# A change to a kernel

A Trainium2 kernel in raw Bass. Each change is traced through the code before it is run; then its result is given, and at the end why.

## The inputs

From the reference program:

~~~python
kernel_name = 'mk_early_fusion_d1_tok_img512_r4_732556'
~~~

The reference program's inputs, by name, type and shape:

~~~text
x: float32 [16, 2, 104, 104]
txt: float32 [16, 512, 128]
L0_tok_gamma: float32 [10, 104, 104]
L0_tok_beta: float32 [10, 104, 104]
L0_tok_W: float32 [128, 10, 8, 8]
L0_tok_b: float32 [128]
L0_attn_log_decay: float32 [128]
L0_attn_mix_w: float32 [128, 128]
L0_attn_mix_b: float32 [128]
L0_ffn_Wg: float32 [128, 8]
L0_ffn_Wgu: float32 [8, 128, 512]
L0_ffn_bgu: float32 [8, 512]
L0_ffn_Wd: float32 [8, 256, 128]
L0_ffn_bd: float32 [8, 128]
~~~

## The kernel

This version passes the check below. Parts that the changes do not touch are left out, as marked.

~~~python
from contextlib import ExitStack
import concourse.bass as bass
from concourse import mybir
F32 = mybir.dt.float32
F32R = mybir.dt.float32r
U32 = mybir.dt.uint32
I32 = mybir.dt.int32
ALU = mybir.AluOpType
ACT = mybir.ActivationFunctionType
AXX = mybir.AxisListType.X
P = 128
D = 128
# ... lines 13 to 25 left out
E = 8
HID = 256
HT = HID // P
W4 = 4
# ... lines 30 to 34 left out
SLOT = 256
SUB = SLOT // P
# ... lines 37 to 53 left out
QUAD = 4
GROUP_POS = max(b - a for a, b in GROUPS) * W4 * 2
def tile_group(k):
    return next(g for g in range(len(GROUPS)) if k < TILE0[g + 1])
def table_at(k):
    g = tile_group(k)
    return g * 2 * QUAD * -(-KMAX // QUAD) + k - TILE0[g]
def first_of_group(k):
    return k in TILE0
def last_of_group(k):
    return k + 1 in TILE0
C_ID, C_AVG, C_IOTA, C_EXP = 0, 128, 128 + PI, 128 + PI + E
C_LOW = C_EXP + 2 * (NA + NB)
C_W = C_LOW + 2
NXG = [(0, 4), (4, 4), (8, 4), (12, 1)]
STEPS = [(g, nx0, w) for g in range(G) for nx0, w in NXG]
KG = len(NXG)
# ... lines 71 to 78 stand in the diff
AT = dict(text_load=(5, 8), text_stats=(4, 3), text_var=(4, 4), norm1=(4, 5), z_norm=(4, 14),
          z_T=(3, 11), text_decay=(3, 12), text_sums=(3, 13), text_y=(2, 0),
          mix=(2, 5), mixed=(2, 6), mixed_stats=(2, 7), mixed_var=(2, 8), norm2=(2, 9), x_norm=(2, 12),
          x_T=(1, 2), x_keep=(1, 3), logits=(1, 6), keep_logits=(1, 9), top_value=(1, 11), top_index=(1, 14),
          gate_exp=(1, 15), routing=(1, 15), rank=(0, 1), place=(0, 2), weights=(0, 3))
TEXT_STEPS = ("text_load", "text_stats", "text_var", "norm1", "z_norm", "z_T", "text_decay", "text_sums", "text_y")
SCATTER_SLOTS = (3, 4, 6, 7, 8, 11, 12, 13)
TABLE_SLOT, PAD_SLOT, RESULT_SLOT = 4, 6, 10
def due(step, i, s):
    lead, slot = AT[step]
    return s == slot and (IMG_CHUNKS if step in TEXT_STEPS else 0) <= i + lead < CHUNKS
def chunk_of(step, i):
    return i + AT[step][0]
TILE_FROM = [b * SLOTS + 1 for a, b in GROUPS]
TILE_TO = TILE_FROM[1:] + [TILE_FROM[-1] + 2 * KT[-1]]
GATHER_LAG = 6
GATHER_FROM = [b + GATHER_LAG for b in TILE_TO]
# ... lines 96 to 100 left out
NW = 5
NYB = 4
# ... lines 103 to 112 left out
UNITS_AT = by_slot([p for g in range(len(GROUPS)) for p in spread(
    [(k, t) for k in range(TILE0[g], TILE0[g + 1]) for t in range(HT)], TILE_FROM[g], TILE_TO[g])])
# ... lines 115 to 120 left out
assert max(STORES_AT) < ITERS * SLOTS, max(STORES_AT)
def units(i, s):
    return UNITS_AT.get(i * SLOTS + s, [])
def opens(i, s):
    return OPENS_AT.get(i * SLOTS + s, [])
def gathers(i, s):
    return GATHERS_AT.get(i * SLOTS + s, [])
def combines(i, s):
    return COMBINES_AT.get(i * SLOTS + s, [])
def stores(i, s):
    return STORES_AT.get(i * SLOTS + s, [])
def needed(spans, n):
    last = min(n * W4 + W4, G * NY) - 1
    return 1 + next(i for i, (g, nx0, w) in enumerate(spans) if g * NY + nx0 <= last < g * NY + nx0 + w)
def wait(eng, sem, value):
    if value > 0:
        eng.wait_ge(sem, value)
# ... lines 138 to 144 stand in the diff
        def sb(name, shape, dt=F32):
            return ctx.enter_context(nc.sbuf_tensor(name, shape, dt))
        def bank(name):
            return ctx.enter_context(nc.psum_tensor(name, [P, 512], F32))
        def sem(name):
            return ctx.enter_context(nc.semaphore(name))
        cst = sb("cst", [P, C_W])
        ident = cst[:, C_ID:C_ID + P]
        avg = cst[0:PI, C_AVG:C_AVG + PI]
        iota = cst[:, C_IOTA:C_IOTA + E]
# ... lines 155 to 162 stand in the diff
        tile_i = sb("tile_i", [1, KMAX + TILES], I32)
        tile_f = sb("tile_f", [1, KMAX + TILES])
        tri_r = sb("tri_r", [P, P], F32R)
        ones_r = sb("ones_r", [P, P], F32R)
        wtokT = sb("wtokT", [P, NSRC * D])
        mixT = sb("mixT", [P, D])
        tokb_col = sb("tokb_col", [P, 1])
        pow_s = sb("pow_s", [P, NA * NB])
        pow_t = sb("pow_t", [P, NA * NB])
        one = sb("one", [P, 1])
        nhalf = sb("nhalf", [P, W4])
        euler = sb("euler", [P, W4])
        gbT = sb("gbT", [P, NSRC * NY * 2 * NY])
        h_img = sb("h_img", [P, G * NY * D])
        wtok = h_img[:, 0:NSRC * D]
        mixw = h_img[:, NSRC * D:(NSRC + 1) * D]
        bgu_rows = h_img[0:4 * E, (NSRC + 1) * D:(NSRC + 2) * D]
# ... lines 180 to 188 left out
        gbraw = [part(8 * ROWS), h_img[:, 2 * ROWS:4 * ROWS]]
        top[0] -= 8 * ROWS
        xgT = [part(NSRC * W4 * PI) for _ in range(2)]
        bias_e = xgT[1][:, 0:NY * PI]
        zs_i = part(GB * T_IMG)
        cum_i = part(GB * T_IMG)
        top[0] = 0
        y_img = part(G * NY * PI)
        top[0] = 6 * ROWS
        xrow = [part(SUB * D) for _ in range(NX)]
        xT = [part(SLOT) for _ in range(2)]
        sil = [part(SLOT) for _ in range(3)]
        hid = [part(SLOT) for _ in range(4)]
        yrow = [part(SUB * D) for _ in range(NYB)]
        assert top[0] <= 16 * ROWS, top[0]
        top[0] = 16 * ROWS
# ... lines 205 to 214 stand in the diff
        dec = z_i[:, 4 * (NA + NB):4 * (NA + NB) + 4]
        xt = [sb(f"xt{i}", [P, W4 * D]) for i in range(NXT)]
        z = sb("z", [P, W4 * D])
        zs = sb("zs", [P, W4 * D])
        cum = sb("cum", [P, W4 * D])
        yT = sb("yT", [P, W4 * D])
        x2 = [sb(f"x2{i}", [P, W4 * D]) for i in range(NX2)]
        x2T = sb("x2T", [P, W4 * D])
        lg = sb("lg", [P, W4 * E])
        hit = sb("hit", [P, W4 * 2 * E])
        mask = sb("mask", [P, W4 * E], F32R)
        more = sb("more", [P, E])
        seen = [sb(f"seen{i}", [P, E], F32R) for i in range(2)]
        rank = sb("rank", [P, W4 * E])
        spot = sb("spot", [P, W4 * 2 * E])
        pos = sb("pos", [P, CHUNKS * W4 * 2], I32)
# ... lines 231 to 242 left out
        zero_rows = sb("zero_rows", [P, SUB * D])
# ... lines 244 to 272 left out
        dn_ps = [bank("dn0"), bank("dn1")]
        tr_ps = bank("tr")
        mx_ps = bank("mx")
        quad = gu_ps + [xT_ps, dn_ps[1]]
        avg_ps = tr_ps
        beta_ps = dn_ps[0]
        beta_banks = [quad[2], quad[3], tr_ps, mx_ps]
        conv_ps = [dn_ps[0], mx_ps]
        N = {}
        for name in ("const ldec vecs rows wtok wmix bgu wgate gb gx0 gx1 gx2 wall "
                     "setup index index_ok zero_ok pos_zero seen_zero spare pad_ok padded small gb_even gb_odd wT wT_out gbT gbT_out rows_hi rows_ok tri_ok ones_ok "
# ... lines 284 to 290 left out
                     "xTt_ok xs_ok gu_ok sil_ok h_ok dn_ok y_row_ok half_ok sum_ok").split():
            N[name] = sem("s_" + name)
        W = type("Sems", (), N)
        xrow_in = [sem(f"s_xrow_in{i}") for i in range(NX)]
        wts_in = [sem(f"s_wts_in{i}") for i in range(NW)]
        yrow_out = [sem(f"s_yrow_out{i}") for i in range(NYB)]
# ... lines 297 to 325 left out
        def stored_before(k):
            return 16 * (k // NYB + 1)
# ... lines 328 to 332 left out
        def _(sp):
# ... lines 334 to 342 left out
                        if t == 0:
                            sp.dma_start(xraw5[0:PI, 0, c, :, :].rearrange("p r w -> p (r w)"),
                                         img.rearrange("b (n r) w -> n b (r w)", r=PATCH)).then_inc(s, 16)
                            continue
                        body = img[:, HP:S - HP, :].rearrange("b (n r) w -> n b (r w)", r=PATCH)
                        if t == 1:
                            sp.dma_start(xraw5[0:PI - GB, 1, c, :, :].rearrange("p r w -> p (r w)"), body).then_inc(s, 16)
                            sp.dma_start(xraw5[PI - GB:PI, 1, c, 0:HP, :], img[:, S - HP:S, :]).then_inc(s, 16)
                        else:
                            sp.dma_start(xraw5[GB:PI, 2, c, :, :].rearrange("p r w -> p (r w)"), body).then_inc(s, 16)
                            sp.dma_start(xraw5[0:GB, 2, c, HP:PATCH, :], img[:, 0:HP, :]).then_inc(s, 16)
            for i, (k0, k1) in enumerate(((0, 8), (8, 10))):
                for v, p0 in ((gamma, 0), (beta, NY)):
                    sp.dma_start(gb4[i][p0:p0 + NY].rearrange("p k r w -> p k (r w)"),
                                 v[k0:k1].rearrange("k (n r) w -> n k (r w)", r=PATCH)).then_inc(W.gb, 16)
            load_images(0)
# ... lines 359 to 367 stand in the diff
                sp.dma_start(xt[b % NXT][:, :].rearrange("p (j d) -> p j d", j=W4),
                             txt[b, :, :].rearrange("(p j) d -> p j d", j=W4)).then_inc(xt_in[b % NXT], 16)
            load_images(1)
            sp.wait_ge(W.zero_ok, 1)
            for g in range(len(GROUPS)):
                sp.dma_start(xbuf[ROW0[g] + E * CAP[g]:ROW0[g + 1], :].rearrange("(e p s) d -> p e (s d)", e=E, s=SUB),
                             zero_rows[:, :].unsqueeze(1).to_broadcast([P, E, SUB * D])).then_inc(W.spare, 16)
            for n in range(IMG_CHUNKS, FIRST + AT["text_load"][0]):
                load_text(n)
            for j in range(HT):
# ... lines 378 to 390 stand in the diff
                g = tile_group(k)
                q = (k - TILE0[g]) % QUAD
                if q == 0:
                    m = min(QUAD, TILE0[g + 1] - k)
                    c = table_at(k)
                    for part_, top_ in ((0, E - 1), (QUAD * -(-KMAX // QUAD), ROW0[g + 1] - SLOT)):
                        known[part_ > 0] = nc.values_load_multi_w_load_instructions(
                            table[0:1, part_ + c:part_ + c + m], engines=[sp.engine], min_val=0 if part_ == 0 else ROW0[g],
                            max_val=top_, skip_runtime_bounds_check_because=inside)[1]
                return known[False][q], known[True][q]
            def pad(g):
                sp.wait_ge(W.pad_ok, g + 1)
                rows = nc.values_load_multi_w_load_instructions(
                    pad_row[0:1, g * E:(g + 1) * E], engines=[sp.engine], min_val=ROW0[g], max_val=ROW0[g] + E * CAP[g] - SLOT,
                    skip_runtime_bounds_check_because=inside)[1]
                for row in rows:
                    sp.dma_start(xbuf[bass.ds(row, SLOT), :].rearrange("(p s) d -> p s d", s=SUB),
                                 zero_rows[:, :].rearrange("p (s d) -> p s d", s=SUB)).then_inc(W.padded, 16)
            def load_tile(k):
                g = tile_group(k)
                if first_of_group(k):
                    sp.wait_ge(W.padded, 16 * E * (g + 1))
                    sp.wait_ge(W.spare, 16 * len(GROUPS))
                    sp.wait_ge(W.table_ok, g + 1)
                    for n in range(GROUPS[g][1] - NX2, GROUPS[g][1]):
                        sp.wait_ge(sent[n % NX2], sent_before(n))
                e, row = look_up(k)
# ... lines 418 to 427 stand in the diff
                g = tile_group(k)
                sp.dma_start(ybuf[g][(k - TILE0[g]) * SLOT:(k - TILE0[g] + 1) * SLOT, :].rearrange("(p s) d -> p s d", s=SUB),
                             yrow[k % NYB].rearrange("p (s d) -> p s d", s=SUB)).then_inc(yrow_out[k % NYB], 16)
            def store_out(n):
                b = n % NG
                sp.wait_ge(W.sum_ok, n + 1)
                if n >= IMG_CHUNKS:
                    sp.dma_start(out[n - IMG_CHUNKS, T_IMG:T, :].rearrange("(p j) d -> p j d", j=W4),
                                 gat[b][:, 0:W4 * D].rearrange("p (j d) -> p j d", j=W4)).then_inc(gat_out[b], 16)
                    return
                for j in range(width(n)):
                    g, nx = divmod(n * W4 + j, NY)
                    dst = out[g * GB:(g + 1) * GB, 0:T_IMG, :].rearrange("b (y q) d -> q y b d", q=NY)[nx]
                    sp.dma_start(dst, gat[b][0:PI, j * D:(j + 1) * D]).then_inc(gat_out[b], 16)
            for i in range(FIRST, ITERS):
                for s in range(SLOTS):
                    for k, t in units(i, s):
                        if t == 0:
                            if not any(first_of_group(m) for m in range(k + 1, k + AHEAD + 1)):
                                load_tile(k + AHEAD)
                        else:
                            if k >= 2 and not any(first_of_group(m) for m in range(k - 1, k + 1)):
                                store_tile(k - 2)
                            if last_of_group(k):
# ... lines 452 to 466 left out
        def _(pe):
            def mm(o, l, r, a, z_):
                return nc.tensor.matmul(o, l, r, start=a, stop=z_)
# ... lines 470 to 478 left out
            gbanks = [quad[2], quad[3], tr_ps, mx_ps, dn_ps[0]]
# ... lines 480 to 488 left out
            for j in range(NSRC):
                last = mm(beta_ps[:, 0:T_IMG], wtokT[:, j * D:(j + 1) * D], gbT4[:, j, :, NY:2 * NY], j == 0, j == NSRC - 1)
            last.then_inc(W.beta_mm, 1)
            def image_mean(g):
                pe.wait_ge(W.im_aggr, g + 1)
                mm(avg_ps[0:PI, 0:1], avg, mvi[0:PI, 0:1], True, True).then_inc(W.im_mean, 1)
            def image_var(g):
                pe.wait_ge(W.im_sq, g + 1)
                mm(avg_ps[0:PI, 1:2], avg, ims[0:PI, 2:3], True, True).then_inc(W.im_var, 1)
# ... lines 498 to 522 left out
            def image_conv(s):
# ... lines 524 to 528 left out
                for i in range(w):
                    for j in range(NSRC):
                        last = mm(conv_ps[s % 2][0:PI, i * D:(i + 1) * D],
# ... lines 532 to 560 left out
            pe.wait_ge(W.rows_ok, 1)
# ... lines 562 to 564 left out
            def mix(n):
# ... lines 566 to 575 left out
                for j in range(width(n)):
                    lhs = yT[:, j:j + W4 * (P - 1) + 1:W4] if n >= IMG_CHUNKS else y_img[:, (n * W4 + j) * PI:(n * W4 + j + 1) * PI]
                    mm(mx_ps[0:p, j * D:(j + 1) * D], lhs, mixT[:, :], j == 0, False)
                w = width(n)
                mm(mx_ps[0:p, 0:w * D], ones_r[0:2, 0:p], mixb2[:, 0:w * D], False, True).then_inc(W.mix_ok, 1)
# ... lines 581 to 598 left out
            def logits(n):
                p = parts(n)
                pe.wait_ge(W.x2T_ok, n + 1)
                for j in range(width(n)):
                    last = mm(tr_ps[0:p, j * E:(j + 1) * E], x2T[:, j * p:(j + 1) * p], wg[:, :], True, True)
                last.then_inc(W.lg_ok, 1)
            def ranks(n):
# ... lines 606 to 609 left out
                ones = ones_r[0:p, 0:p]
                mask3 = mask[0:p, 0:w * E].rearrange("p (j e) -> p j e", e=E)
                o = mx_ps[0:p, 0:w * E]
                last = mm(o, tri_r[0:p, 0:p], mask[0:p, 0:w * E], True, False)
                for j in range(w - 1):
                    last = mm(mx_ps[0:p, (j + 1) * E:w * E].rearrange("p (j e) -> p j e", e=E), ones,
                              mask3[:, j:j + 1, :].to_broadcast([p, w - 1 - j, E]), False, first and j == w - 2)
                if not first:
                    pe.wait_ge(W.seen_ok, n)
                    last = mm(o.rearrange("p (j e) -> p j e", e=E), ones,
                              seen[n % 2][0:p, :].unsqueeze(1).to_broadcast([p, w, E]), False, True)
                last.then_inc(W.rank_ok, 1)
                if n + 1 == GROUPS[group_of(n)][1]:
                    pe.wait_ge(W.seen_ok, n + 1)
                    mm(mx_ps[0:p, 64:64 + E], ones, seen[(n + 1) % 2][0:p, :], True, True).then_inc(W.count_ok, 1)
            def tile_T(k):
                pe.wait_ge(xrow_in[k % NX], 16 * (k // NX + 1))
                wait(pe, W.xs_ok, k)
                for s in range(SUB):
                    last = nc.tensor.transpose(xT_ps[:, s * P:(s + 1) * P], xrow[k % NX][:, s * D:(s + 1) * D], ident)
                last.then_inc(W.xTt_ok, 1)
            def gate_up(k, t):
                q = k * HT + t
                if t == 0:
                    pe.wait_ge(wts_in[k % NW], 32 * (k // NW + 1))
                    pe.wait_ge(W.xs_ok, k + 1)
                wait(pe, W.h_ok, q - 2)
                for half in range(2):
                    c0 = half * HID + t * P
                    last = mm(gu_ps[q % 3][:, half * SLOT:(half + 1) * SLOT], wts[k % NW][:, c0:c0 + P], xT[k % 2], True, True)
                last.then_inc(W.gu_ok, 1)
            def down(k):
                pe.wait_ge(W.h_ok, (k + 1) * HT)
                wait(pe, W.y_row_ok, k - 1)
# ... lines 644 to 652 stand in the diff
                        if t == 0 and first_of_group(k):
                            tile_T(k)
                        if t == 0 and not last_of_group(k):
                            tile_T(k + 1)
                        gate_up(k, t)
                        if t == 1:
                            if not first_of_group(k):
                                down(k - 1)
                            if last_of_group(k):
                                down(k)
                    if due("rank", i, s):
                        ranks(chunk_of("rank", i))
                    if due("x_T", i, s):
                        x_T(chunk_of("x_T", i))
                    if due("mix", i, s):
                        mix(chunk_of("mix", i))
                    if due("logits", i, s):
# ... lines 670 to 673 left out
        def _(act):
            copy = nc.scalar.copy
            for dst, src, s in ((dec[:, 0:1], log_decay.rearrange("(p o) -> p o", o=1), W.ldec),
                                (wtok.rearrange("p (o n) -> p o n", o=1), tokW.rearrange("m (o k) -> m o k", o=1), W.wtok),
                                (mixw, mix_w, W.wmix),
                                (bgu_rows, bgu.rearrange("e (k q) -> (e k) q", q=P), W.bgu)):
                act.dma_start(dst, src).then_inc(s, 16)
            act.preload_act_table(ACT.Silu)
            act.wait_ge(W.wT, 1)
            copy(wtokT[:, 0:4 * D], quad[0][:, 0:4 * D]).then_inc(W.wT_out, 1)
            copy(wtokT[:, 4 * D:5 * D], quad[1][:, 0:D]).then_inc(W.wT_out, 1)
            copy(mixT[:, :], quad[1][:, D:2 * D]).then_inc(W.wT_out, 1)
            copy(bguT[:, :], quad[1][:, 2 * D:2 * D + 4 * E]).then_inc(W.wT_out, 1)
            gbanks = [quad[2], quad[3], tr_ps, mx_ps, dn_ps[0]]
            act.wait_ge(W.gb, 64)
            for j in range(1, NSRC, 2):
                copy(patch5[0:2 * NY, j, :, :, :], gb_of[j]).then_inc(W.gb_odd, 1)
# ... lines 691 to 698 stand in the diff
                    act.wait_ge(W.gbT, NSRC)
                else:
                    act.wait_ge(W.im_tr, KG * NSRC)
                for j in range(ACT_SOURCES[g], NSRC):
                    for dst, v in shifted(j):
                        last = nc.scalar.activation(dst, v, ACT.Identity, bias=ims[0:PI, 3:4], scale=ims[0:PI, 5:6])
                last.then_inc(W.im_pad_act, 1)
            act.wait_ge(W.beta_mm, 1)
            act.wait_ge(W.vecs, 16)
            nc.scalar.activation(bias_e.rearrange("p (q b) -> p q b", b=GB),
                                 beta_ps[:, 0:T_IMG].unsqueeze(2).to_broadcast([P, T_IMG, GB]),
                                 ACT.Identity, bias=tokb_col[:, 0:1]).then_inc(W.beta_out, 1)
            image_norm(0)
            act.wait_ge(W.beta_tr, 1)
            for k in range(4):
                w = min(4, NY - 4 * k)
                for g in range(G):
                    last = copy(h_tiles[:, 4 * k:4 * k + w, g, :], beta_banks[k][0:PI, 0:w * D].rearrange("p (x d) -> p x d", d=D))
# ... lines 717 to 744 left out
                    act.wait_ge(W.xT_ok, n - NX2 + 1)
                for j in range(width(n)):
                    last = nc.scalar.activation(x2[n % NX2][0:p, j * D:(j + 1) * D], h1_of(n)[0:p, j * D:(j + 1) * D], ACT.Identity,
                                                bias=sh2[0:p, j:j + 1], scale=rs2[0:p, j:j + 1])
                last.then_inc(W.x2_ok, 1)
            def x_keep(n):
                act.wait_ge(W.xT_ok, n + 1)
                wait(act, W.lg_ok, n)
                copy(x2T[:, 0:cols_of(n)], tr_ps[:, 0:cols_of(n)]).then_inc(W.x2T_ok, 1)
            def tile_keep(k):
                act.wait_ge(W.xTt_ok, k + 1)
                wait(act, W.gu_ok, (k - 1) * HT)
                copy(xT[k % 2], xT_ps[:, 0:SLOT]).then_inc(W.xs_ok, 1)
            def silu(k, t):
                q = k * HT + t
                act.wait_ge(W.gu_ok, q + 1)
# ... lines 761 to 785 stand in the diff
                        x_norm(chunk_of("x_norm", i))
                    if due("z_norm", i, s):
                        z_norm(chunk_of("z_norm", i))
        @block.gpsimd
        def _(pool):
            tt = nc.gpsimd.tensor_tensor
            nc.gpsimd.memset(euler[:, :], 2.718281828459045).then_inc(W.setup, 1)
            nc.gpsimd.memset(nhalf[:, :], -0.5).then_inc(W.setup, 1)
            nc.gpsimd.iota(after_i[:, :], [[1, P]], base=0, channel_multiplier=-1).then_inc(W.index, 1)
            for g in range(len(GROUPS)):
                nc.gpsimd.iota(off_i[:, g * E:(g + 1) * E], [[CAP[g], E]], base=ROW0[g], channel_multiplier=0).then_inc(W.index, 1)
                nc.gpsimd.iota(tile_i[:, KMAX + TILE0[g]:KMAX + TILE0[g + 1]], [[SLOT, KT[g]]], base=ROW0[g],
                               channel_multiplier=0).then_inc(W.index, 1)
            nc.gpsimd.iota(tile_i[:, 0:KMAX], [[1, KMAX]], base=0, channel_multiplier=0).then_inc(W.index, 1)
            pool.wait_ge(W.setup, 2)
            pool.wait_ge(W.dec1, 1)
            tt(dec[:, 2:3], euler[:, 0:1], dec[:, 1:2], ALU.pow).then_inc(W.dec2, 1)
            pool.wait_ge(W.powin, 1)
# ... lines 804 to 810 stand in the diff
            def decayed_image_sums(i):
                g, nx0, w = SUM_PARTS[i]
                nx1 = nx0 + w
                yv = y_img.rearrange("p (g x y b) -> p g x y b", x=NY, g=G, b=GB)[:, g, nx0:nx1]
                tt(yv, cum_i.rearrange("p (b y x) -> p x y b", b=GB, y=NY)[:, nx0:nx1],
                   pow_t[:, REV:REV + T_IMG].rearrange("p (o y x) -> p x y o", o=1, y=NY)[:, nx0:nx1]
                   .to_broadcast([P, w, NY, GB]), ALU.mult).then_inc(W.im_y, 1)
            rstd(ims[:, 5:6], ims[:, 4:5], 1, W.im_eps, W.im_rstd, 1, PI)
            tt(pows[:, NA + NB:], dec_b[:, NA + NB:], cst[:, C_EXP + NA + NB:C_EXP + 2 * (NA + NB)], ALU.pow).then_inc(W.pow_done, 1)
            for s in range(len(STEPS)):
                g, nx0, w = STEPS[s]
                if s == KG - 3:
                    rstd(ims[:, 5:6], ims[:, 4:5], 1, W.im_eps, W.im_rstd, 2, PI)
                if s == KG + 2:
                    pool.wait_ge(W.im_cum, 1)
                    pool.wait_ge(W.im_pad, G)
# ... lines 827 to 833 left out
                tt(ish[0:PI, 0:w], inm[0:PI, 0:w], irs[0:PI, 0:w], ALU.mult).then_inc(W.im_sh, 1)
# ... lines 835 to 837 left out
            def norm1(n):
# ... lines 839 to 843 left out
                tt(sh1[:, :], nm1[:, :], rs1[:, :], ALU.mult).then_inc(W.sh1_ok, 1)
            def norm2(n):
# ... lines 846 to 850 left out
                tt(sh2[0:p, 0:w], nm2[0:p, 0:w], rs2[0:p, 0:w], ALU.mult).then_inc(W.sh2_ok, 1)
            def gate_exp(n):
# ... lines 853 to 855 left out
                tt(ex[0:p, 0:w], euler[0:p, 0:w], gap[0:p, 0:w], ALU.pow).then_inc(W.ex_ok, 1)
            def text_y(n):
# ... lines 858 to 860 left out
                tt(yT[:, :], cum[:, :], pow_t[:, REV + T_IMG:REV + T], ALU.mult).then_inc(W.y_ok, 1)
            def scatter(n, m):
# ... lines 863 to 869 left out
                nc.gpsimd.indirect_dma_start(out=xbuf, out_offset=bass.IndirectOffsetOnAxis(pos[0:p, c:c + 1], 0),
                                             in_=x2[n % NX2][0:p, m // 2 * D:(m // 2 + 1) * D], in_offset=None
                                             ).then_inc(sent[n % NX2], 16)
            def gather(n, j, k):
                p, b, g = parts(n), n % NG, group_of(n)
                if j == 0 and k == 0:
                    if GROUPS[g][0] == n:
                        pool.wait_ge(W.ypos_ok, g + 1)
                        for m in range(TILE0[g + 1] - NYB, TILE0[g + 1]):
                            pool.wait_ge(yrow_out[m % NYB], stored_before(m))
# ... lines 880 to 882 left out
                nc.gpsimd.indirect_dma_start(out=gat[b][0:p, (k * W4 + j) * D:(k * W4 + j + 1) * D], out_offset=None, in_=ybuf[g],
                                             in_offset=bass.IndirectOffsetOnAxis(ypos[0:p, c:c + 1], 0)).then_inc(gat_in[b], 16)
# ... lines 885 to 899 left out
        def _(dve):
# ... lines 901 to 910 left out
            V.tensor_copy(ones_r[:, :], one[:, :].to_broadcast([P, P])).then_inc(W.ones_ok, 1)
# ... lines 912 to 921 left out
            V.tensor_scalar(dec[:, 3:4], dec[:, 2:3], 1.0, None, ALU.add).then_inc(W.dec3, 1)
# ... lines 923 to 925 left out
            V.tensor_copy(dec_b, dec[:, 0:1].to_broadcast([P, 2 * (NA + NB)])).then_inc(W.powin, 1)
# ... lines 927 to 956 left out
            def image_squares(g):
# ... lines 958 to 961 left out
                V.tensor_tensor(ims[0:PI, 1:2], mvi[0:PI, 0:1], ims[0:PI, 0:1], ALU.subtract).then_inc(W.im_dev, 1)
                dve.wait_ge(W.im_dev, 2 * g + 2)
                V.scalar_tensor_tensor(ims[0:PI, 2:3], ims[0:PI, 1:2], ims[0:PI, 1:2], mvi[0:PI, 1:2],
                                       ALU.mult, ALU.add).then_inc(W.im_sq, 1)
            def image_eps(g):
                dve.wait_ge(W.im_var, g + 1)
                V.tensor_scalar(ims[0:PI, 4:5], avg_ps[0:PI, 1:2], 1e-7, None, ALU.add).then_inc(W.im_eps, 1)
            def image_norm(g):
# ... lines 970 to 975 left out
                sc = (ims[0:PI, 0:1], ims[0:PI, 5:6], ALU.subtract, ALU.mult)
# ... lines 977 to 981 left out
            def image_gamma(s):
                g, nx0, w = STEPS[s]
                wait(dve, W.im_conv, s - 1)
                for j in range(NSRC):
                    dve.wait_ge(W.im_tr, s * NSRC + j + 1)
                    V.tensor_tensor(xgT[s % 2][:, j * W4 * PI:(j * W4 + w) * PI].rearrange("p (x y b) -> p x y b", x=w, b=GB),
                                    quad[j][:, 0:w * PI].rearrange("p (x y b) -> p x y b", x=w, b=GB),
                                    gbT4[:, j, nx0:nx0 + w, 0:NY].unsqueeze(3).to_broadcast([P, w, NY, GB]),
                                    ALU.mult).then_inc(W.im_xg, 1)
            def image_tokens(s):
# ... lines 992 to 994 left out
                V.tensor_tensor(hv, conv_ps[s % 2][0:PI, 0:w * D].rearrange("p (x d) -> p x d", d=D),
                                hv, ALU.add).then_inc(W.im_h, 1)
# ... lines 997 to 1008 left out
                V.tensor_scalar(ive[0:PI, 0:w], imv[0:PI, 1:2 * w:2], 1e-5, None, ALU.add).then_inc(W.im_ve, 1)
                wait(dve, W.im_sh, s)
                V.tensor_scalar(inm[0:PI, 0:w], imv[0:PI, 0:2 * w:2], -1.0, None, ALU.mult).then_inc(W.im_neg, 1)
            def image_decay(s):
# ... lines 1013 to 1016 left out
                V.tensor_tensor(zs_i.rearrange("p (b y x) -> p x y b", b=GB, y=NY)[:, nx0:nx0 + w],
                                tr_ps[:, 0:w * PI].rearrange("p (x y b) -> p x y b", x=w, b=GB),
                                pow_s[:, 0:T_IMG].rearrange("p (y x o) -> p x y o", o=1, y=NY)[:, nx0:nx0 + w]
                                .to_broadcast([P, w, NY, GB]), ALU.mult).then_inc(W.im_zs, 1)
            def image_sums(g):
                dve.wait_ge(W.im_zs, (g + 1) * KG)
                wait(dve, W.im_y, 3 * g)
                for b in range(GB):
                    last = V.tensor_tensor_scan(cum_i[:, b * T_IMG:(b + 1) * T_IMG], one[:, :].to_broadcast([P, T_IMG]),
                                                zs_i[:, b * T_IMG:(b + 1) * T_IMG], 0.0, ALU.mult, ALU.add)
# ... lines 1027 to 1037 left out
            for s in range(len(STEPS)):
# ... lines 1039 to 1044 left out
                elif s < LAST:
# ... lines 1046 to 1049 left out
                if s == 0:
                    dve.wait_ge(W.pow_done, 2)
                    for dst, o in ((pow_s, 0), (pow_t, NA + NB)):
                        V.tensor_tensor(dst[:, :].rearrange("p (a b) -> p a b", a=NA),
                                        pows[:, o:o + NA].unsqueeze(2).to_broadcast([P, NA, NB]),
                                        pows[:, o + NA:o + NA + NB].unsqueeze(1).to_broadcast([P, NA, NB]),
# ... lines 1056 to 1075 left out
            def mixed(n):
# ... lines 1077 to 1079 left out
                V.tensor_tensor(h1_of(n)[0:p, 0:w * D], mx_ps[0:p, 0:w * D], skip[0:p, 0:w * D], ALU.add).then_inc(W.h1_ok, 1)
# ... lines 1081 to 1087 left out
            def mixed_var(n):
# ... lines 1089 to 1097 left out
                V.tensor_scalar(ve2[0:p, 0:w], mv2[0:p, 1:2 * w:2], 1e-5, None, ALU.add).then_inc(W.ve2_ok, 1)
# ... lines 1099 to 1112 left out
            def top_index(n):
# ... lines 1114 to 1120 left out
                V.tensor_tensor(gap[0:p, 0:w], top8[0:p, 1:w * E:E], top8[0:p, 0:w * E:E], ALU.subtract).then_inc(W.gap_ok, 1)
            def routing(n):
# ... lines 1123 to 1128 left out
                V.tensor_tensor(hit4, iota[0:p].unsqueeze(1).unsqueeze(1).to_broadcast([p, w, 2, E]),
                                top2.unsqueeze(3).to_broadcast([p, w, 2, E]), ALU.is_equal).then_inc(W.hit_ok, 1)
                dve.wait_ge(W.hit_ok, n + 1)
                wait(dve, W.rank_ok, n)
                V.tensor_tensor(mask[0:p, 0:w * E].rearrange("p (j e) -> p j e", e=E), hit4[:, :, 0, :], hit4[:, :, 1, :],
                                ALU.add).then_inc(W.mask_ok, 1)
# ... lines 1135 to 1141 left out
                V.tensor_reduce(more[0:p, :], by_tile, AXX, ALU.add).then_inc(W.more_ok, 1)
# ... lines 1143 to 1147 left out
                V.tensor_tensor(seen[(n + 1) % 2][0:p, :], more[0:p, :], seen[n % 2][0:p, :].bitcast(F32), ALU.add).then_inc(W.seen_ok, 1)
            def weights(n):
# ... lines 1150 to 1153 left out
                V.tensor_scalar(ex1[0:p, 0:w], ex[0:p, 0:w], 1.0, None, ALU.add).then_inc(W.ex1_ok, 1)
# ... lines 1155 to 1158 left out
            def place(n):
# ... lines 1160 to 1166 left out
                V.tensor_tensor(rank[0:p, 0:w * E].rearrange("p (j e) -> p j e", e=E),
                                mx_ps[0:p, 0:w * E].rearrange("p (j e) -> p j e", e=E),
                                off.unsqueeze(1).to_broadcast([p, w, E]), ALU.add).then_inc(W.rk_ok, 1)
# ... lines 1170 to 1172 left out
                V.tensor_tensor(spot[0:p, 0:w * 2 * E].rearrange("p (j k e) -> p j k e", k=2, e=E),
                                hit[0:p, 0:w * 2 * E].rearrange("p (j k e) -> p j k e", k=2, e=E),
                                rank[0:p, 0:w * E].rearrange("p (j o e) -> p j o e", o=1, e=E).to_broadcast([p, w, 2, E]),
# ... lines 1176 to 1179 left out
            def tile_table(g):
# ... lines 1181 to 1185 left out
                V.tensor_tensor(pad_row[:, g * E:(g + 1) * E], mx_ps[0:1, 64:64 + E], off_f[0:1, g * E:(g + 1) * E],
                                ALU.add).then_inc(W.pad_ok, 1)
                V.tensor_scalar(need_i[0:p, 0:E], mx_ps[0:p, 64:64 + E], float(SLOT - 1), None, ALU.add).then_inc(W.table_step, 1)
# ... lines 1189 to 1192 left out
                V.tensor_scalar(need_f[0:p, E:2 * E], need_i[0:p, E:2 * E], -float(SLOT), float(CAP[g]), ALU.mult, ALU.add).then_inc(W.table_step, 1)
                dve.wait_ge(W.table_step, done + 4)
                V.tensor_tensor_scan(need_f[0:p, 2 * E:3 * E], one[0:p, :].to_broadcast([p, E]), need_f[0:p, 0:E], 0.0,
                                     ALU.mult, ALU.add).then_inc(W.table_step, 1)
# ... lines 1197 to 1199 left out
                V.tensor_tensor(over, need_f[0:1, 2 * E:3 * E].unsqueeze(1).to_broadcast([1, n, E]),
                                tile_f[:, 0:n].unsqueeze(2).to_broadcast([1, n, E]), ALU.is_le).then_inc(W.table_step, 1)
                dve.wait_ge(W.table_step, done + 6)
                V.tensor_reduce(tile_e[:, 0:n], over, AXX, ALU.add).then_inc(W.table_step, 1)
                V.tensor_tensor(skip, over, need_f[0:1, E:2 * E].unsqueeze(1).to_broadcast([1, n, E]), ALU.mult).then_inc(W.table_step, 1)
                dve.wait_ge(W.table_step, done + 8)
                V.tensor_reduce(row_f[:, 0:n], skip, AXX, ALU.add).then_inc(W.table_step, 1)
                V.tensor_scalar(table[:, c:c + n], tile_e[:, 0:n], float(E - 1), None, ALU.min).then_inc(W.table_step, 1)
                dve.wait_ge(W.table_step, done + 10)
                V.tensor_tensor(table[:, c1:c1 + n], row_f[:, 0:n], tile_f[:, KMAX + k0:KMAX + k0 + n],
                                ALU.add).then_inc(W.table_step, 1)
# ... lines 1211 to 1213 left out
            def places_of_results(g):
# ... lines 1215 to 1218 left out
                V.tensor_tensor(step_f[0:p, 0:E], need_f[0:p, 2 * E:3 * E], need_f[0:p, 0:E], ALU.subtract).then_inc(W.place_step, 1)
                dve.wait_ge(W.place_step, done + 1)
                V.scalar_tensor_tensor(step_f[0:p, E:2 * E], step_f[0:p, 0:E], float(SLOT), off_f[0:p, g * E:(g + 1) * E],
                                       ALU.mult, ALU.subtract).then_inc(W.place_step, 1)
                dve.wait_ge(W.place_step, done + 2)
                V.tensor_copy(step_f[0:p, 2 * E:2 * E + 1], step_f[0:p, E:E + 1]).then_inc(W.place_step, 1)
                V.tensor_tensor(step_f[0:p, 2 * E + 1:3 * E], step_f[0:p, E + 1:2 * E], step_f[0:p, E:2 * E - 1],
                                ALU.subtract).then_inc(W.place_step, 1)
# ... lines 1227 to 1229 left out
                V.tensor_tensor(over, here.unsqueeze(2).to_broadcast([p, m, E]),
                                off_f[0:p, g * E:(g + 1) * E].unsqueeze(1).to_broadcast([p, m, E]), ALU.is_ge).then_inc(W.place_step, 1)
                dve.wait_ge(W.place_step, done + 5)
                V.tensor_tensor(moved, over, step_f[0:p, 2 * E:3 * E].unsqueeze(1).to_broadcast([p, m, E]), ALU.mult
                                ).then_inc(W.place_step, 1)
                dve.wait_ge(W.place_step, done + 6)
                V.tensor_reduce(shift_f[0:p, 0:m], moved, AXX, ALU.add).then_inc(W.place_step, 1)
                dve.wait_ge(W.place_step, done + 7)
                V.tensor_tensor(ypos[0:p, a * W4 * 2:a * W4 * 2 + m], here, shift_f[0:p, 0:m], ALU.add).then_inc(W.ypos_ok, 1)
# ... lines 1239 to 1245 left out
            def text_var(n):
# ... lines 1247 to 1255 left out
                V.tensor_scalar(ve1[:, :], mv1[:, 1:2 * W4:2], 1e-5, None, ALU.add).then_inc(W.ve1_ok, 1)
                wait(dve, W.sh1_ok, b)
                V.tensor_scalar(nm1[:, :], mv1[:, 0:2 * W4:2], -1.0, None, ALU.mult).then_inc(W.nm1_ok, 1)
            def text_decay(n):
                b = n - IMG_CHUNKS
                dve.wait_ge(W.zT_ok, b + 1)
                wait(dve, W.cum_ok, b)
                V.tensor_tensor(zs[:, :].rearrange("p (q j) -> p q j", j=W4), tr_ps[:, :].rearrange("p (j q) -> p q j", j=W4),
                                pow_s[:, T_IMG:T].rearrange("p (q j) -> p q j", j=W4), ALU.mult).then_inc(W.zs_ok, 1)
            def text_sums(n):
                b = n - IMG_CHUNKS
                dve.wait_ge(W.zs_ok, b + 1)
                wait(dve, W.y_ok, b)
                V.tensor_tensor_scan(cum[:, :], one[:, :].to_broadcast([P, T_TXT]), zs[:, :], carry[:, b:b + 1],
                                     ALU.mult, ALU.add).then_inc(W.cum_ok, 1)
            def hidden(k, t):
                q = k * HT + t
                dve.wait_ge(W.gu_ok, q + 1)
                dve.wait_ge(W.sil_ok, q + 1)
# ... lines 1275 to 1280 stand in the diff
                rows = [[gat[b][0:p, (k * W4 + j) * D:(k * W4 + j + 1) * D] for j in range(w)] for k in range(2)]
                wn = [[w2[0:p, (n * 2 + k) * W4 + j:(n * 2 + k) * W4 + j + 1] for j in range(w)] for k in range(2)]
                for j in range(w):
                    last = V.scalar_tensor_tensor(rows[1][j], rows[1][j], wn[1][j], h1_of(n)[0:p, j * D:(j + 1) * D], ALU.mult, ALU.add)
                last.then_inc(W.half_ok, 1)
                dve.wait_ge(W.half_ok, n + 1)
                for j in range(w):
                    last = V.scalar_tensor_tensor(rows[0][j], rows[0][j], wn[0][j], rows[1][j], ALU.mult, ALU.add)
                last.then_inc(W.sum_ok, 1)
            for i in range(FIRST, ITERS):
# ... lines 1291 to 1296 stand in the diff
                        weights(chunk_of("weights", i))
                    for g in range(len(GROUPS)):
                        if s == TABLE_SLOT and i == GROUPS[g][1] - 1:
                            tile_table(g)
                        if s == RESULT_SLOT and i == GROUPS[g][1] - 1:
                            places_of_results(g)
                    if due("text_stats", i, s):
                        text_stats(chunk_of("text_stats", i))
                    if due("text_var", i, s):
                        text_var(chunk_of("text_var", i))
                    if due("mixed", i, s):
                        mixed(chunk_of("mixed", i))
                    if due("mixed_stats", i, s):
                        mixed_stats(chunk_of("mixed_stats", i))
                    if due("mixed_var", i, s):
                        mixed_var(chunk_of("mixed_var", i))
# ... lines 1313 to 1339 left out
def kernel(**inputs):
# ... lines 1341 to 1346 left out
    for name in _INS:
# ... lines 1348 to 1351 left out
        args.append(nc.dram_tensor(f"in_{name}_dram", a.shape, _mybir.dt.from_np(a.dtype), kind="ExternalInput").ap())
    c = shape_constants()
    arrays["in_const_dram"] = c
    args.append(nc.dram_tensor("in_const_dram", c.shape, _mybir.dt.from_np(c.dtype), kind="ExternalInput").ap())
    args.append(nc.dram_tensor("comb_dram", (2, E, 512), F32, kind="Internal").ap())
    args.append(nc.dram_tensor("out_0_dram", (B, T, D), F32, kind="ExternalOutput").ap())
# ... lines 1358 to 1360 left out
~~~

## The check

Each version is built for the chip and then run in the instruction-level simulator with its race detector on. The run must end, and the outputs must be finite and agree with the reference within bounds. A version can fail by a data race, a semaphore race, a deadlock, NaN or inf, wrong values, a read of memory that it has not written, or a refusal by the build. The simulator fills memory that was never written with NaN and refuses most reads of bytes that still belong to an earlier tile. The race detector takes semaphore waits and drains, with what follows from them, as order. Queue order serves between TensorE's matmuls and transposes, except in the row-tile case below; on another engine it does not order a compute instruction's write after an earlier compute instruction's read, whatever the distance. It also counts as data races, when nothing orders them, two engines on one PSUM bank and 32-partition quadrant, reads included; two matmuls from different row tiles of one tiling mode into one bank and quadrant; and two Pool instructions in which different Q7 cores both read or both write the same 16 partitions, the cores being counted from each operand's start partition. A wait on an engine's compute instruction covers its earlier compute instructions. Most reads of SBUF or PSUM bytes last written under another tensor's name are refused, padding included.

## Change 1, to the kernel above

~~~diff
--- before.py
+++ after.py
@@ -71,8 +71,8 @@
 LAST = len(STEPS) - 1
 ACT_SOURCES = (3, 4)
 SUM_PARTS = [(0, 0, W4), (0, W4, W4), (0, 2 * W4, NY - 2 * W4), (1, 0, 3), (1, 3, NY - 3)]
-W_DN, W_B = 512, 768
-W_COLS = W_B + 4
+W_DN, W_B, W_BD = 512, 768, 772
+W_COLS = W_BD + D
 SLOTS = 16
 FIRST = -4
 ITERS = 30
@@ -138,7 +138,6 @@
 def program(nc, x, txt, gamma, beta, tokW, tokb, log_decay, mix_w, mix_b, Wg, Wgu, bgu, Wd, bd, consts, comb_dram, out):
     ctx = ExitStack()
     wall = nc.dram_tensor("wall", (E, P, W_COLS), F32, kind="Internal").ap()
-    bias2 = nc.dram_tensor("bias2", (E, 2, SUB * D), F32, kind="Internal").ap()
     xbuf = nc.dram_tensor("xbuf", (ROW0[-1], D), F32, kind="Internal").ap()
     ybuf = [nc.dram_tensor(f"ybuf{g}", (KT[g] * SLOT, D), F32, kind="Internal").ap() for g in range(len(GROUPS))]
     with ctx:
@@ -155,8 +154,7 @@
         low_row = cst[0:2, C_ID + 1:C_ID + 2]
         wg = sb("wg", [P, E])
         bguT = sb("bguT", [P, 4 * E])
-        rows2 = sb("rows2", [2, W4 * D + E * D], F32R)
-        mixb2 = rows2[:, 0:W4 * D]
+        mixb2 = sb("mixb2", [2, W4 * D], F32R)
         after_i = sb("after_i", [P, P], I32)
         off_i = sb("off_i", [P, len(GROUPS) * E], I32)
         off_f = sb("off_f", [P, len(GROUPS) * E])
@@ -205,10 +203,9 @@
         h_txt = [part(W4 * D) for _ in range(B)]
         gat_all = sb("gat", [P, NG * 2 * W4 * D])
         gat = [gat_all[:, i * 2 * W4 * D:(i + 1) * 2 * W4 * D] for i in range(NG)]
-        rows2_raw = gat_all[0:2, 0:W4 * D + E * D]
-        rows2_hi = gat_all[0:2, 2 * W4 * D + E * D:4 * W4 * D + 2 * E * D][:, 0:W4 * D + E * D].bitcast(F32R)
+        mixb_raw = gat_all[0:2, 0:W4 * D]
+        mixb_hi = gat_all[0:2, W4 * D:2 * W4 * D].bitcast(F32R)
         wts = [sb(f"wts{i}", [P, W_COLS]) for i in range(NW)]
-        bdt = [sb(f"bdt{i}", [2, SUB * D], F32R) for i in range(NW)]
         z_i = sb("z_i", [P, W4 * D])
         dec_b = z_i[:, 0:2 * (NA + NB)]
         pows = z_i[:, 2 * (NA + NB):4 * (NA + NB)]
@@ -359,9 +356,8 @@
             sp.dma_start(tokb_col[:, :], tokb.rearrange("(p o) -> p o", o=1)).then_inc(W.vecs, 16)
             sp.dma_start(wg[:, :], Wg).then_inc(W.wgate, 16)
             for q in range(2):
-                sp.dma_start(rows2_raw[q:q + 1, 0:W4 * D].rearrange("p (j n) -> p j n", j=W4),
+                sp.dma_start(mixb_raw[q:q + 1, :].rearrange("p (j n) -> p j n", j=W4),
                              mix_b.rearrange("(a o n) -> a o n", a=1, o=1).to_broadcast([1, W4, D])).then_inc(W.rows, 16)
-                sp.dma_start(rows2_raw[q:q + 1, W4 * D:], bd.rearrange("(o e) n -> o (e n)", o=1)).then_inc(W.rows, 16)
             def load_text(n):
                 b = n - IMG_CHUNKS
                 wait(sp, W.h1_ok, n - NXT + 1 if b >= NXT else 0)
@@ -378,13 +374,10 @@
                 sp.dma_start(wall[:, :, W_DN + j * D:W_DN + (j + 1) * D], Wd[:, j * P:(j + 1) * P, :]).then_inc(W.wall, 16)
             sp.dma_start(wall[:, :, 0:W_DN], Wgu).then_inc(W.wall, 16)
             sp.wait_ge(W.wT_out, 4)
-            sp.dma_start(wall[:, :, W_B:W_COLS].rearrange("e p c -> p e c"),
+            sp.dma_start(wall[:, :, W_B:W_BD].rearrange("e p c -> p e c"),
                          bguT[:, :].rearrange("p (e c) -> p e c", c=4)).then_inc(W.wall, 16)
-            sp.wait_ge(W.rows_ok, 1)
-            for j in range(SUB):
-                sp.dma_start(bias2[:, :, j * D:(j + 1) * D].rearrange("e p n -> p e n"),
-                             rows2[:, W4 * D:].bitcast(F32).rearrange("p (e n) -> p e n", e=E)).then_inc(W.wall, 16)
-            sp.wait_ge(W.wall, 96)
+            sp.dma_start(wall[:, :, W_BD:W_COLS], bd.unsqueeze(1).to_broadcast([E, P, D])).then_inc(W.wall, 16)
+            sp.wait_ge(W.wall, 80)
             inside = "the table's entries are clamped when it is made"
             known = {}
             def look_up(k):
@@ -418,10 +411,8 @@
                 wait(sp, W.xTt_ok, k - NX + 1)
                 sp.dma_start(xrow[k % NX].rearrange("p (s d) -> p s d", s=SUB),
                              xbuf[bass.ds(row, SLOT), :].rearrange("(p s) d -> p s d", s=SUB)).then_inc(xrow_in[k % NX], 16)
-                wait(sp, W.dn_ok, k - NW + 1)
+                wait(sp, W.y_row_ok, k - NW + 1)
                 sp.dma_start(wts[k % NW][:, :], wall[bass.ds(e, 1), :, :].rearrange("o p c -> (o p) c")
-                             ).then_inc(wts_in[k % NW], 16)
-                sp.dma_start(bdt[k % NW][:, :].bitcast(F32), bias2[bass.ds(e, 1), :, :].rearrange("o p n -> (o p) n")
                              ).then_inc(wts_in[k % NW], 16)
             def store_tile(k):
                 sp.wait_ge(W.y_row_ok, k + 1)
@@ -644,9 +635,9 @@
                 for s in range(SUB):
                     o = dn_ps[k % 2][:, s * D:(s + 1) * D]
                     for t in range(HT):
-                        mm(o, hid[(k * HT + t) % 4][:, s * P:(s + 1) * P], wts[k % NW][:, W_DN + t * D:W_DN + (t + 1) * D],
-                           s == 0 and t == 0, False)
-                mm(dn_ps[k % 2][:, 0:SUB * D], ones_r[0:2, :], bdt[k % NW][:, :], False, True).then_inc(W.dn_ok, 1)
+                        last = mm(o, hid[(k * HT + t) % 4][:, s * P:(s + 1) * P],
+                                  wts[k % NW][:, W_DN + t * D:W_DN + (t + 1) * D], t == 0, t == HT - 1)
+                last.then_inc(W.dn_ok, 1)
             for i in range(FIRST, ITERS):
                 for s in range(SLOTS):
                     for k, t in units(i, s):
@@ -691,8 +682,8 @@
             for j in range(NSRC):
                 act.wait_ge(W.gbT, j + 1)
                 copy(gbT[:, j * NY * 2 * NY:(j + 1) * NY * 2 * NY], gbanks[j][:, 0:NY * 2 * NY]).then_inc(W.gbT_out, 1)
-            act.wait_ge(W.rows, 64)
-            nc.scalar.mul(rows2_hi, rows2_raw, low_row).then_inc(W.rows_hi, 1)
+            act.wait_ge(W.rows, 32)
+            nc.scalar.mul(mixb_hi, mixb_raw, low_row).then_inc(W.rows_hi, 1)
             def image_norm(g):
                 act.wait_ge(W.im_shift, g + 1)
                 if g == 0:
@@ -761,25 +752,14 @@
                 wait(act, W.h_ok, q - 2)
                 nc.scalar.activation(sil[q % 3], gu_ps[q % 3][:, 0:SLOT], ACT.Silu,
                                      bias=wts[k % NW][:, W_B + t:W_B + t + 1]).then_inc(W.sil_ok, 1)
-            def row_keep(k):
-                act.wait_ge(W.dn_ok, k + 1)
-                if k >= NYB:
-                    act.wait_ge(yrow_out[k % NYB], stored_before(k - NYB))
-                copy(yrow[k % NYB], dn_ps[k % 2][:, 0:SUB * D]).then_inc(W.y_row_ok, 1)
             for i in range(FIRST, ITERS):
                 for s in range(SLOTS):
                     for k, t in units(i, s):
                         if t == 0 and first_of_group(k):
                             tile_keep(k)
                         silu(k, t)
-                        if t == 0:
-                            if not last_of_group(k):
-                                tile_keep(k + 1)
-                            if k > 1 and not first_of_group(k) and not first_of_group(k - 1):
-                                row_keep(k - 2)
-                        elif last_of_group(k):
-                            row_keep(k - 1)
-                            row_keep(k)
+                        if t == 0 and not last_of_group(k):
+                            tile_keep(k + 1)
                     if due("x_keep", i, s):
                         x_keep(chunk_of("x_keep", i))
                     if due("x_norm", i, s):
@@ -804,7 +784,7 @@
             pool.wait_ge(W.const, 16)
             tt(pows[:, 0:NA + NB], dec_b[:, 0:NA + NB], cst[:, C_EXP:C_EXP + NA + NB], ALU.pow).then_inc(W.pow_done, 1)
             pool.wait_ge(W.rows_hi, 1)
-            tt(rows2[:, :], rows2_raw, rows2_hi.bitcast(F32), ALU.subtract).then_inc(W.rows_ok, 1)
+            tt(mixb2[:, :], mixb_raw, mixb_hi.bitcast(F32), ALU.subtract).then_inc(W.rows_ok, 1)
             def rstd(out_, var, w, ready, done, count, p):
                 pool.wait_ge(ready, count)
                 tt(out_[0:p, 0:w], var[0:p, 0:w], nhalf[0:p, 0:w], ALU.pow).then_inc(done, 1)
@@ -1275,6 +1255,15 @@
                 wait(dve, W.dn_ok, k - 1)
                 V.scalar_tensor_tensor(hid[q % 4], gu_ps[q % 3][:, SLOT:2 * SLOT], wts[k % NW][:, W_B + HT + t:W_B + HT + t + 1],
                                        sil[q % 3], ALU.add, ALU.mult).then_inc(W.h_ok, 1)
+            def row_keep(k):
+                dve.wait_ge(W.dn_ok, k + 1)
+                dve.wait_ge(wts_in[k % NW], 16 * (k // NW + 1))
+                if k >= NYB:
+                    dve.wait_ge(yrow_out[k % NYB], stored_before(k - NYB))
+                V.tensor_tensor(yrow[k % NYB].rearrange("p (s d) -> p s d", s=SUB),
+                                dn_ps[k % 2][:, 0:SUB * D].rearrange("p (s d) -> p s d", s=SUB),
+                                wts[k % NW][:, W_BD:W_COLS].unsqueeze(1).to_broadcast([P, SUB, D]), ALU.add
+                                ).then_inc(W.y_row_ok, 1)
             def combine(n):
                 p, w, b = parts(n), width(n), n % NG
                 dve.wait_ge(gat_in[b], gathered_before(n))
@@ -1291,6 +1280,11 @@
                 for s in range(SLOTS):
                     for k, t in units(i, s):
                         hidden(k, t)
+                        if t == 0 and k > 1 and not first_of_group(k) and not first_of_group(k - 1):
+                            row_keep(k - 2)
+                        elif t == 1 and last_of_group(k):
+                            row_keep(k - 1)
+                            row_keep(k)
                     if due("place", i, s):
                         place(chunk_of("place", i))
                     if due("weights", i, s):
~~~

### Trace

1. The diff, hunk by hunk.
 - Constants: `W_BD = 772`, `W_COLS = W_BD + D` = 900 (was 772).
 - DRAM `bias2` is removed.
 - `rows2` (2 x 1536) becomes `mixb2` (2 x 512), F32R.
 - `rows2_raw`/`rows2_hi` become `mixb_raw`/`mixb_hi` inside `gat_all`; the five `bdt` tiles go.
 - SP setup: the `bd` row loads go, and with them their increments of `W.rows`.
 - SP wall: the bias column range becomes `W_B:W_BD`, a broadcast of `bd` fills `W_BD:W_COLS`, the `rows_ok` wait goes, and the final wait is 80.
 - `load_tile`: the reuse wait moves from `dn_ok` to `y_row_ok`; the second DMA on `wts_in` goes.
 - `down`: each `s` half gets its own start and stop; the bias matmul goes.
 - ACT: `W.rows` wait 32, `mixb_hi`; `row_keep` removed from ACT.
 - Pool: `mixb2` subtraction.
 - DVE: a new `row_keep` adding the bias, and calls to it after `hidden`.

2. Space and setup counts. `wts` grows by 128 x 4 x 5 = 2560 B per partition; `bdt` gives back 256 x 4 x 5 = 5120 B and `rows2` shrinks by 4096 B. The total falls. `W.rows`: `for q in range(2)` leaves one DMA each, 2 x 16 = 32, which matches `act.wait_ge(W.rows, 32)`.

3. The mix rows. `mixb_raw` is columns 0:512 of `gat_all`, written by the two DMAs; `mixb_hi` is columns 512:1024, written by the ACT multiplication after the wait. Pool waits `W.rows_hi` 1 and writes all of `mixb2`. PE's `pe.wait_ge(W.rows_ok, 1)` stands before the mixing matmuls, which read `mixb2[:, 0:w * D]` with w at most 4, so within 512. Written before read, under its own name. Closed.

4. The wall count. Increments on `W.wall`: two in the `for j in range(HT)` loop, one for `Wgu`, one for `bguT`, one for the broadcast of `bd`: 5 x 16 = 80. `sp.wait_ge(W.wall, 80)` therefore covers every column: 0:512, 512:768, 768:772, 772:900. `bd` is [E, D] (the removed line flattened it as `(o e) n`), so `unsqueeze(1).to_broadcast([E, P, D])` matches the destination's [E, P, 128]. A DMA source may repeat. No `rows2` is read now, so the dropped `rows_ok` wait guarded nothing that remains on SP.

5. The per-tile weight load. After the change `load_tile(k)` has one DMA with `.then_inc(wts_in[k % NW], 16)`. Before there were two, giving 32 per tile. Question: do all waiters on `wts_in` agree with 16 per load? The new DVE line says `dve.wait_ge(wts_in[k % NW], 16 * (k // NW + 1))`, which agrees. The other printed waiter is in `gate_up`, on PE: `pe.wait_ge(wts_in[k % NW], 32 * (k // NW + 1))`. No hunk covers that line: the PE hunk begins inside `down`, after it.

6. Run it by hand with NW = 5. Tile 0: `load_tile(0)` puts `wts_in[0]` at 16. `gate_up(0, 0)` waits for `wts_in[0] >= 32 * 1 = 32`. The next increment of `wts_in[0]` comes from `load_tile(5)`, which would bring it to 32.

7. Can `load_tile(5)` issue while PE stands at tile 0? Before its weights DMA it executes `wait(sp, W.y_row_ok, k - NW + 1)`, that is `y_row_ok >= 1`. The only increment of `y_row_ok` is now in DVE's `row_keep`, and its first call, `row_keep(0)`, waits for `dn_ok >= 1`. `dn_ok` is raised by PE's `down(0)`, which waits `h_ok >= 2`. `h_ok` comes from `hidden(0, t)`, which waits `gu_ok >= 1`, raised by `gate_up(0, 0)`. That matmul stands behind the wait for 32. The cycle is closed: PE waits for SP, SP for DVE, DVE for PE. The size of `AHEAD`, on an omitted line, does not alter it, because the wait inside `load_tile(5)` stands however early it is called. The Trainium skill's page on debugging hangs names an unsatisfiable set of semaphore waits as a usual cause of a hang.

8. Could a left-out line raise `wts_in`? All loads go through `load_tile`, whose weights DMA is printed, and the old total of 32 came exactly from its two DMAs. Nothing printed supplies another 16. PE therefore never gets past the first tile.

9. The remaining places, `down`. With `t == 0` as start for both halves, s = 1 clears the written bits of the whole bank on the quadrants, by the PSUM page of the Trainium skill. It clears bits, not data, and the s = 0 group has already finished both its matmuls. Columns 0:128 keep their sums. Closed.

10. The new `row_keep`. Its operands are one PSUM input (`dn_ps`), one SBUF input (`wts`, columns 772:900) and an SBUF output; VectorE may take one PSUM input. The half views are [P, 2, 128] on all three. `dn_ok >= k + 1` orders the read after the matmuls, and PE's `wait(pe, W.y_row_ok, k - 1)` in `down(k)` guards reuse of the bank two tiles later. The wait on `yrow_out` carries over from ACT. Reuse of `wts` now waits for the DVE read through `y_row_ok`, which itself follows `down` of that tile.

11. Queue order of the DVE calls. At tile k, t = 0, `row_keep(k - 2)` needs `down(k - 2)`, issued on PE after `gate_up(k - 1, 1)`, whose waits concern earlier `hidden` calls. At the last tile, `row_keep(k - 1)` and `row_keep(k)` follow `hidden(k, 1)`, and `down(k)` needs `y_row_ok >= k - 1`, given by `row_keep(k - 2)` at t = 0. This order makes no cycle of its own.

12. Weighing. The reworked bias path, wall count and PSUM flags hold on the printed lines. The unmatched threshold in `gate_up` is certain on every schedule: 16 arrives, 32 is asked, and the next 16 depends on PE itself. The forecast is a hang at the first expert tile.

Verdict before the run: it deadlocks (chance of passing: 3 in 100).

### Result

The version deadlocked.

~~~text
DeadlockException: Deadlock detected!
simulate(): machine quiescent with 8 timeline(s) still parked — deadlock:
  Core 0: DVE waits for PE, PE waits for SP, SP waits for DVE.
  Core 0: DVE is stuck at I-9586 (EventSemaphore, just before kernel.py:1256): s_gu_ok (Sem216) is 0 and must be >= 1. PE I-3167 (Matmult, kernel.py:460) would add 1, but comes 2 instructions after I-3165, where PE is stuck; 227 more instructions would add to it.
  Core 0: PE is stuck at I-3165 (EventSemaphore, just before kernel.py:460): s_wts_in0 (Sem228) is 16 and must be >= 32. SP I-263 (DMACopy, kernel.py:415) would add 16, but comes 1 instruction after I-12884, where SP is stuck; 21 more instructions would add to it.
  Core 0: SP is stuck at I-12884 (FusedRegOps, just before kernel.py:415): s_y_row_ok (Sem220) is 0 and must be >= 1. DVE I-9663 (TensorTensor, kernel.py:1263) would add 1, but comes 50 instructions after I-9586, where DVE is stuck; 113 more instructions would add to it.
  Core 0: PL is stuck at I-7467 (EventSemaphore, just before kernel.py:850): s_pos_ok (Sem209) is 4 and must be >= 5. DVE I-9597 (TensorReduce, kernel.py:1158) would add 1, but comes 6 instructions after I-9586, where DVE is stuck; 18 more instructions would add to it.
  Core 0: ACT is stuck at I-5931 (Activation, kernel.py:753): s_gu_ok (Sem216) is 0 and must be >= 1. PE I-3167 (Matmult, kernel.py:460) would add 1, but comes 2 instructions after I-3165, where PE is stuck; 227 more instructions would add to it.
~~~

## Trying a fix

Steps 5 to 7 found this fault: PE is stuck with s_wts_in0 at 16, asked for 32, in gate_up. SP's next 16 sits behind s_y_row_ok >= 1, and DVE's row_keep, which would raise it, comes after its own stuck wait on s_gu_ok. The threshold must become 16 per load.

~~~diff
--- before.py
+++ after.py
@@ -623,5 +623,5 @@
                 q = k * HT + t
                 if t == 0:
-                    pe.wait_ge(wts_in[k % NW], 32 * (k // NW + 1))
+                    pe.wait_ge(wts_in[k % NW], 16 * (k // NW + 1))
                     pe.wait_ge(W.xs_ok, k + 1)
                 wait(pe, W.h_ok, q - 2)
~~~

Each tile now raises wts_in by 16, and both printed waiters, in gate_up and row_keep, ask for 16 per use, so PE passes tile 0 and the cycle opens. No space or count changes elsewhere. The remaining risk is a second fault behind the hang: the bias path in row_keep, the reuse of a wts buffer through y_row_ok, or a left-out waiter still counting 32. The trace found the first two sound, so a pass is likely. Chance of passing: 85 in 100.

The patched version passed the check.

The run confirms the threshold of 16 and, for the checker, the new bias path behind it, which the hang had hidden; the patched version was not run on a chip. The patch cures the fault: the wait again counts the full increment of the one DMA that fills `wts`. It gives up no part of the change. Restoring a second DMA would also reach 32, but would take back part of the change.

## Why change 1 failed

The wait in `gate_up` asked for 32 per load, and the one remaining DMA adds 16. Before the change each tile's load raised `wts_in[k % NW]` twice, once for `wts` and once for `bdt`, and the factor 32 in `gate_up` was right for that pair. With the `bdt` load gone, 16 is the full increment of the DMA that carries every byte of `wts`.

A chip would hang as well: the wait cannot be satisfied there either.

The trace in hindsight. The forecast was right. Step 5 decided it, setting the single 16 against the unchanged 32 in `gate_up`; steps 6 and 7 followed it to the cycle that the message prints. Step 7 set the unprinted size of `AHEAD` aside, and the message agrees: SP is parked just before the load that would add 16. The hang itself left the new `row_keep`, the start flags in `down` and the DVE call order of steps 9 to 11 untested; the patched version, which keeps them, settles those doubts for the checker. The trace named no second fault, and the run showed none.

To carry over. When a change alters how many DMAs increment a shared semaphore, recompute the threshold of every waiter on it, including those on other engines outside the diff.
